# A change to a kernel

A Trainium2 kernel in Tile for eight cores. Each change is traced through the code before it is run; then its result is given, and at the end why.

## The inputs

From the reference program:

~~~python
kernel_name = 'mk_prb_d1_jaxref_r8_8ea115'
_drawn_inputs = setup_float32
def setup_float32(seed: int=0):
    np.random.seed(seed)
    _w = jnp.asarray
    def _L0_attn_setup():
        import jax, jax.numpy as jnp
        import numpy as np
        N_EMBD = 128
        N_HEAD = 16
        HEAD_DIM = N_EMBD // N_HEAD
        LATENT_DIM = N_EMBD // 2
        B, T = (4, 256)
        key = jax.random.key(0)
        ks = jax.random.split(key, 5)
        def init(k, fan_in, fan_out):
            bound = 1.0 / np.sqrt(fan_in)
            return jax.random.uniform(k, (fan_in, fan_out), jnp.float32, -bound, bound)
        return {'x': jax.random.normal(ks[0], (B, T, N_EMBD), jnp.float32), 'Wc_down': init(ks[1], N_EMBD, LATENT_DIM), 'Wq_up': init(ks[2], LATENT_DIM, N_EMBD), 'Wkv_up': init(ks[3], LATENT_DIM, 2 * HEAD_DIM), 'Wc_proj': init(ks[4], N_EMBD, N_EMBD)}
    _L0_attn_in = _L0_attn_setup()
    def _L0_ffn_setup():
        import jax, jax.numpy as jnp
        import numpy as np
        B, S, D, F, E, NS, K = (2, 128, 128, 512, 8, 8, 2)
        FS = F // NS
        key = jax.random.key(0)
        ks = jax.random.split(key, 8)
        scale = 0.02
        return {'hidden_states': jax.random.normal(ks[0], (B, S, D), jnp.float32), 'gate_W': jax.random.normal(ks[1], (E, D), jnp.float32) * scale, 'w1_e': jax.random.normal(ks[2], (E, D, F), jnp.float32) * scale, 'w3_e': jax.random.normal(ks[3], (E, D, F), jnp.float32) * scale, 'w2_e': jax.random.normal(ks[4], (E, F, D), jnp.float32) * scale, 'w1_s': jax.random.normal(ks[5], (NS, D, FS), jnp.float32) * scale, 'w3_s': jax.random.normal(ks[6], (NS, D, FS), jnp.float32) * scale, 'w2_s': jax.random.normal(ks[7], (NS, FS, D), jnp.float32) * scale}
    _L0_ffn_in = _L0_ffn_setup()
    _d = {'L0_attn_x': _L0_attn_in['x'], 'L0_attn_Wc_down': _L0_attn_in['Wc_down'], 'L0_attn_Wq_up': _L0_attn_in['Wq_up'], 'L0_attn_Wkv_up': _L0_attn_in['Wkv_up'], 'L0_attn_Wc_proj': _L0_attn_in['Wc_proj'], 'L0_ffn_gate_W': _L0_ffn_in['gate_W'], 'L0_ffn_w1_e': _L0_ffn_in['w1_e'], 'L0_ffn_w3_e': _L0_ffn_in['w3_e'], 'L0_ffn_w2_e': _L0_ffn_in['w2_e'], 'L0_ffn_w1_s': _L0_ffn_in['w1_s'], 'L0_ffn_w3_s': _L0_ffn_in['w3_s'], 'L0_ffn_w2_s': _L0_ffn_in['w2_s']}
    _x0 = _d['L0_attn_x']
    _d['L0_attn_x'] = jax.random.normal(jax.random.fold_in(jax.random.key(0), 1), (8, 512, 128), dtype=_x0.dtype)
    del _x0
    return _d
def setup_float32(seed=0):
    import zlib
    import numpy as np
    out = dict(_drawn_inputs(seed))
    spreads = {}
    factors = {'L0_attn_Wc_down': 2.803,
     'L0_attn_Wq_up': 8.0,
     'L0_attn_Wkv_up': 2.872,
     'L0_attn_Wc_proj': 2.883,
     'L0_ffn_gate_W': 8.0,
     'L0_ffn_w1_e': 8.0,
     'L0_ffn_w3_e': 8.0,
     'L0_ffn_w2_e': 8.0,
     'L0_ffn_w1_s': 8.0,
     'L0_ffn_w3_s': 8.0,
     'L0_ffn_w2_s': 8.0}
    for name, (base, spread) in spreads.items():
        noise = np.random.default_rng([zlib.crc32(name.encode()), seed]).standard_normal(out[name].shape)
        drawn = base * np.exp(spread * noise) if base else spread * noise
        out[name] = jnp.asarray(drawn.astype(out[name].dtype))
    for name, factor in factors.items():
        out[name] = (out[name] * factor).astype(out[name].dtype)
    return out
def setup_inputs():
    return {k: jnp.asarray(v).astype(jnp.bfloat16) for k, v in setup_float32(0).items()}
~~~

## The kernel

This version passes the check below.

~~~python
import numpy as np
import ml_dtypes
import concourse.bass as bass
import concourse.tile as tile
from concourse import mybir
F32 = mybir.dt.float32
BF = mybir.dt.bfloat16
ALU = mybir.AluOpType
ACTF = mybir.ActivationFunctionType
AX = mybir.AxisListType
CAP = 64
NS = 32
SHIFT = 55.0
SCALE = float(1.0 / np.sqrt(8.0))
def input_shard_spec():
    return {"L0_attn_x": (("core_a", "core_b", "hbm"), None, None)}
def _consts():
    p = np.arange(128)
    c = {}
    c["ident"] = np.eye(128)
    c["kmask"] = (p[:, None] // 8 == np.arange(16)[None, :]).astype(np.float64)
    s = np.arange(NS)
    c["cmask"] = np.where(s[None, :] > p[:, None], -1e30, 0.0)
    c["tri"] = (p[:, None] < p[None, :]).astype(np.float64)
    c["iota"] = np.tile(np.arange(1, CAP + 1), (128, 1))
    c["kone"] = np.tile(((p % 32 == 16) | (p % 32 == 17)).astype(np.float64)[None, :], (128, 1))
    names = list(c)
    offs, o = {}, 0
    for n in names:
        offs[n] = (o, c[n].shape[1])
        o += c[n].shape[1]
    b = np.concatenate([c[n] for n in names], axis=1).astype(ml_dtypes.bfloat16)
    f = np.zeros((128, 2), np.float32)
    f[:, 0] = np.where((p % 32 >= 8) & (p % 32 < 16), -1.0, 0.0)
    f[:, 1] = 1e-5
    return b, f, offs
def kernel(tc, ins, outs):
    nc = tc.nc
    x = ins["L0_attn_x"]
    wd, wq, wkv, wp = (ins["L0_attn_" + n] for n in ("Wc_down", "Wq_up", "Wkv_up", "Wc_proj"))
    gw = ins["L0_ffn_gate_W"]
    w1, w3, w2 = (ins["L0_ffn_" + n] for n in ("w1_e", "w3_e", "w2_e"))
    w1s, w3s, w2s = (ins["L0_ffn_" + n] for n in ("w1_s", "w3_s", "w2_s"))
    out = outs[0]
    cb, cf, offs = _consts()
    cb_d = nc.inline_tensor(cb, name="cb")
    cf_d = nc.inline_tensor(cf, name="cf")
    from contextlib import ExitStack
    es = ExitStack()
    with es:
        cp = es.enter_context(tc.sbuf_pool(name="cp", bufs=1))
        wk = es.enter_context(tc.sbuf_pool(name="wk", bufs=2))
        pp = es.enter_context(tc.sbuf_pool(name="pp", bufs=3))
        ps = es.enter_context(tc.psum_pool(name="ps", bufs=4))
        def m(shape=(128, 512), dt=F32):
            return ps.tile(list(shape), dt, tag="m", name="m")
        def big(shape):
            return ps.tile(list(shape), F32, tag="s2", name="s2", bufs=2)
        x_sb = cp.tile([128, 4, 128], BF, name="x_sb")
        nc.sync.dma_start(out=x_sb[:], in_=x[0].rearrange("(p i) d -> p i d", i=4))
        cbs = cp.tile([128, cb.shape[1]], BF, name="cbs")
        nc.sync.dma_start(out=cbs[:], in_=cb_d[:, :])
        wd_sb = cp.tile([128, 64], BF, name="wd_sb")
        nc.sync.dma_start(out=wd_sb[:], in_=wd[:, :])
        C = {n: cbs[:, o:o + w] for n, (o, w) in offs.items()}
        cfs = cp.tile([128, 2], F32, name="cfs")
        nc.sync.dma_start(out=cfs[:], in_=cf_d[:, :])
        wqkv = cp.tile([64, 144], BF, name="wqkv")
        nc.scalar.dma_start(out=wqkv[:, 0:128], in_=wq[:, :])
        nc.scalar.dma_start(out=wqkv[:, 128:144], in_=wkv[:, :])
        gw_sb = cp.tile([8, 128], BF, name="gw_sb")
        w1s_sb = cp.tile([128, 8, 64], BF, name="w1s_sb")
        w3s_sb = cp.tile([128, 8, 64], BF, name="w3s_sb")
        nc.sync.dma_start(out=w1s_sb[:], in_=w1s.rearrange("n d f -> d n f"))
        nc.sync.dma_start(out=w3s_sb[:], in_=w3s.rearrange("n d f -> d n f"))
        nc.sync.dma_start(out=gw_sb[:], in_=gw[:, :])
        w2s_sb = cp.tile([128, 4, 128], BF, name="w2s_sb")
        nc.sync.dma_start(out=w2s_sb[:], in_=w2s.rearrange("n f d -> (n f) d").rearrange("(p o) d -> p o d", o=4))
        wp_sb = cp.tile([128, 128], BF, name="wp_sb")
        nc.sync.dma_start(out=wp_sb[:], in_=wp[:, :])
        w1_sb = cp.tile([128, 8, 512], BF, name="w1_sb")
        w3_sb = cp.tile([128, 8, 512], BF, name="w3_sb")
        w2_sb = cp.tile([128, 8, 4, 128], BF, name="w2_sb")
        for q in range(4):
            e0, e1 = 2 * q, 2 * q + 2
            nc.sync.dma_start(out=w1_sb[:, e0:e1, :], in_=w1[e0:e1].rearrange("e d f -> d e f"))
            nc.sync.dma_start(out=w3_sb[:, e0:e1, :], in_=w3[e0:e1].rearrange("e d f -> d e f"))
        for q in range(4):
            e0, e1 = 2 * q, 2 * q + 2
            nc.sync.dma_start(out=w2_sb[:, e0:e1, :, :], in_=w2[e0:e1].rearrange("e (p o) d -> p e o d", o=4))
        eps = cp.tile([128, 1], F32, name="eps")
        nc.gpsimd.memset(eps[:], 1e-5)
        scr = cp.tile([128, 2], F32, name="scr")
        nc.vector.memset(scr[:], 1.0)
        nc.scalar.activation(out=scr[:, 0:1], in_=scr[:, 1:2], func=ACTF.Sqrt)
        dummy = cp.tile([128, 512], BF, name="dummy")
        nc.vector.memset(dummy[:], 0.0)
        ones = cp.tile([128, 128], BF, name="ones")
        nc.gpsimd.memset(ones[:], 1.0)
        one = cp.tile([1, 512], BF, name="one")
        nc.vector.memset(one[:], 1.0)
        warm = m()
        for _ in range(9):
            nc.tensor.matmul(warm[:], lhsT=dummy[:, 0:128], rhs=dummy[:], start=True, stop=True)
        negm = cp.tile([128, 4, 16, 32], BF, name="negm")
        nc.gpsimd.memset(negm[:], 0.0)
        nc.gpsimd.memset(negm[:, :, :, 17], -198.0)
        wqst = cp.tile([128, 2, 4, 4, 32], BF, name="wqst")
        nc.vector.memset(wqst[:], 0.0)
        wkst = cp.tile([128, 2, 4, 32], BF, name="wkst")
        nc.vector.memset(wkst[:], 0.0)
        kpad = cp.tile([128, 4, 512], BF, name="kpad")
        nc.gpsimd.memset(kpad[:], 0.0)
        va = cp.tile([128, 4, 9], BF, name="va")
        nc.gpsimd.memset(va[:], 1.0)
        st = cp.tile([128, 4, 6], F32, name="st")
        mv = cp.tile([128, 4, 2], F32, name="mv")
        for i in range(4):
            nc.vector.bn_stats(out=st[:, i, :], in_=x_sb[:, i, :])
        for i in range(4):
            nc.vector.bn_aggr(out=mv[:, i, :], in_=st[:, i, :])
        rstd = cp.tile([128, 4], F32, name="rstd")
        std = cp.tile([128, 4], F32, name="std")
        nc.scalar.activation(out=std[:], in_=mv[:, :, 1], func=ACTF.Sqrt, bias=eps[:], scale=1.0)
        nc.vector.reciprocal(rstd[:], std[:])
        def warmup(n, w=512):
            for _ in range(n):
                nc.tensor.matmul(warm[:, 0:w], lhsT=dummy[:, 0:128], rhs=dummy[:, 0:w], start=True, stop=True)
        wdT_ps = m((64, 128), BF)
        nc.tensor.transpose(wdT_ps[:], wd_sb[:], C["ident"])
        wdT = cp.tile([64, 128], BF, name="wdT")
        nc.scalar.copy(wdT[:], wdT_ps[:])
        warmup(4, 256)
        xnb = cp.tile([128, 4, 128], BF, name="xnb")
        xh = cp.tile([128, 512], BF, name="xh")
        xhp = xh[:].rearrange("c (p i) -> c i p", i=4)
        xts = []
        for ii in range(2):
            xt_ps = m((128, 2, 128), BF)
            xts.append(xt_ps)
            for i in (2 * ii, 2 * ii + 1):
                nc.vector.tensor_scalar(xnb[:, i, :], x_sb[:, i, :], mv[:, i, 0:1], rstd[:, i:i + 1], op0=ALU.subtract, op1=ALU.mult)
                nc.tensor.transpose(xt_ps[:, i % 2, :], xnb[:, i, :], C["ident"])
        warmup(2, 256)
        wf_ps = m((128, 144))
        nc.tensor.matmul(wf_ps[:], lhsT=wdT[:], rhs=wqkv[:], start=True, stop=True)
        wf = cp.tile([128, 2, 144], BF, name="wf")
        nc.scalar.copy(wf[:, 0, :], wf_ps[:])
        wkrep = cp.tile([128, 16, 8], BF, name="wkrep")
        nc.scalar.copy(wkrep[:], wf[:, 0, None, 128:136].to_broadcast([128, 16, 8]))
        for ii in range(2):
            nc.scalar.copy(xhp[:, 2 * ii:2 * ii + 2, :], xts[ii][:])
        q_ps = m()
        nc.tensor.matmul(q_ps[:], lhsT=wf[:, 0, 0:128], rhs=xh[:], start=True, stop=True)
        kr_ps = m((128, NS))
        nc.tensor.matmul(kr_ps[:], lhsT=wkrep[:].rearrange("l h d -> l (h d)"), rhs=xh[:, 0:NS], start=True, stop=True)
        qt = cp.tile([128, 512], BF, name="qt")
        nc.scalar.copy(qt[:], q_ps[:])
        kbd = cp.tile([128, 16, NS], BF, name="kbd")
        nc.vector.tensor_tensor(kbd[:], C["kmask"][:, :, None].to_broadcast([128, 16, NS]),
                                kr_ps[:, None, :].to_broadcast([128, 16, NS]), op=ALU.mult)
        qa = cp.tile([128, 4, 512], BF, name="qa")
        kk = cp.tile([128, 512], BF, name="kk")
        nc.vector.tensor_tensor(wf[:, 1, :], wf_ps[:], wf[:, 0, :], op=ALU.subtract)
        for z in range(2):
            for r in range(2):
                nc.vector.tensor_copy(wkst[:, z, :, 8 * r:8 * r + 8], wf[:, z, None, 128:136].to_broadcast([128, 4, 8]))
                nc.gpsimd.tensor_copy(wqst[:, z, :, :, 8 * r:8 * r + 8], wf[:, z, 0:128].rearrange("l (g j d) -> l g j d", g=4, j=4))
        warmup(3)
        def sample(g):
            sm = m((128, 4, 4, NS))
            for i in range(4):
                nc.tensor.matmul(sm[:, i, :, :], lhsT=qt[:, i * 128:(i + 1) * 128], rhs=kbd[:, 4 * g:4 * g + 4, :], start=True, stop=(i > 0))
                if i == 0:
                    nc.tensor.matmul(sm[:, 0, :, :], lhsT=C["ident"], rhs=C["cmask"][:, None, :].to_broadcast([128, 4, NS]), start=False, stop=True)
            nc.vector.tensor_reduce(out=negm[:, :, 4 * g:4 * g + 4, 16], in_=sm[:], axis=AX.X, op=ALU.max, negate=True)
        def stack(g):
            qg = m()
            for z in range(2):
                nc.tensor.matmul(qg[:], lhsT=wqst[:, z, g, :, :].rearrange("l j c -> l (j c)"), rhs=xh[:], start=(z == 0), stop=False)
            for i in range(4):
                nc.tensor.matmul(qg[:, i * 128:(i + 1) * 128], lhsT=negm[:, i, 4 * g:4 * g + 4, :].rearrange("p j c -> p (j c)"),
                                 rhs=C["ident"], start=False, stop=(i == 3))
            (nc.scalar.copy if g == 0 else nc.vector.tensor_copy)(qa[:, g, :], qg[:])
        sample(0)
        k_ps = big((128, 2, 512))[:, 0, :]
        for z in range(2):
            nc.tensor.matmul(k_ps, lhsT=wkst[:, z, :, :].rearrange("l j c -> l (j c)"), rhs=xh[:], start=(z == 0), stop=False)
        nc.tensor.matmul(k_ps, lhsT=C["kone"][0:1, :], rhs=one[:], start=False, stop=True)
        kh = cp.tile([128, 512], BF, name="kh")
        nc.scalar.copy(kh[:], k_ps)
        nc.scalar.activation(out=scr[:, 0:1], in_=kh[:, 0:1], func=ACTF.Exp)
        warmup(2)
        stack(0)
        nc.vector.scalar_tensor_tensor(kk[:], kh[:], cfs[:, 0:1], k_ps, op0=ALU.mult, op1=ALU.add)
        for j in range(4):
            r = slice(32 * j, 32 * j + 32)
            nc.vector.tensor_copy(kpad[r, j, :], kk[r, :])
        hs = cp.tile([128, 4, 512], BF, name="hs")
        w1f = w1s_sb[:].rearrange("d n f -> d (n f)").rearrange("d (p o) -> d p o", o=4)
        w3f = w3s_sb[:].rearrange("d n f -> d (n f)").rearrange("d (p o) -> d p o", o=4)
        def shared():
            for o in range(4):
                gp, up_ = m(), m()
                nc.tensor.matmul(gp[:], lhsT=w1f[:, :, o], rhs=xh[:], start=True, stop=True)
                nc.tensor.matmul(up_[:], lhsT=w3f[:, :, o], rhs=xh[:], start=True, stop=True)
                th = wk.tile([128, 512], BF, tag="sg", name="sg")
                nc.scalar.activation(out=th[:], in_=gp[:], func=ACTF.Tanh, scale=0.5)
                t = wk.tile([128, 512], BF, tag="st", name="st")
                nc.vector.scalar_tensor_tensor(t[:], th[:], 1.0, gp[:], op0=ALU.add, op1=ALU.mult)
                nc.vector.scalar_tensor_tensor(hs[:, o, :], t[:], 0.03125, up_[:], op0=ALU.mult, op1=ALU.mult)
                yield
        yt = cp.tile([128, 4, 128], BF, name="yt")
        rla = cp.tile([128, 4, 4, 4], F32, name="rla")
        probs = {}
        def scores(g):
            pa, pb = [], []
            probs[g] = (pa, pb, [])
            def score(dst, j, b, t0):
                n = dst.shape[-1]
                nc.tensor.matmul(dst, lhsT=kpad[:, j, b * 128:(b + 1) * 128], rhs=qa[:, g, t0:t0 + n], start=True, stop=True)
            for jp in range(2):
                for kind in range(2):
                    s2 = big((128, 2, 512))
                    for jj in range(2):
                        j = 2 * jp + jj
                        if kind == 0:
                            score(s2[:, jj, :], j, 0, 0)
                        else:
                            score(s2[:, jj, 0:384], j, 1, 128)
                            score(s2[:, jj, 384:512], j, 3, 384)
                    p = pp.tile([128, 2, 512], BF, tag="pa%d" % kind, name="p", bufs=6)
                    nc.scalar.activation(out=p[:], in_=s2[:], func=ACTF.Exp, scale=SCALE)
                    for a in ((0,) if kind == 0 else (0, 384)):
                        nc.gpsimd.affine_select(out=p[:, :, a:a + 128], in_=p[:, :, a:a + 128], compare_op=ALU.is_ge, fill=0.0, base=0,
                                                pattern=[[0, 2], [1, 128]], channel_multiplier=-1)
                    (pa if kind == 0 else pb).append(p)
                    yield
            s2 = big((128, 4, 256))
            for j in range(4):
                score(s2[:, j, :], j, 2, 256)
            pc = pp.tile([128, 4, 256], BF, tag="pc", name="pc", bufs=3)
            nc.scalar.activation(out=pc[:], in_=s2[:], func=ACTF.Exp, scale=SCALE)
            nc.gpsimd.affine_select(out=pc[:, :, 0:128], in_=pc[:, :, 0:128], compare_op=ALU.is_ge, fill=0.0, base=0,
                                    pattern=[[0, 4], [1, 128]], channel_multiplier=-1)
            probs[g][2].append(pc)
            yield
        def attend(g):
            pa, pb, pcs = probs.pop(g)
            y = m((128, 4, 4, 9))
            for j in range(4):
                A, B = pa[j // 2][:, j % 2, :], pb[j // 2][:, j % 2, :]
                for i in range(4):
                    for b in range(i + 1):
                        if b == 0:
                            w = A[:, i * 128:(i + 1) * 128]
                        elif b == 1:
                            w = B[:, (i - 1) * 128:i * 128]
                        elif b == 2:
                            w = pcs[0][:, j, (i - 2) * 128:(i - 1) * 128]
                        else:
                            w = B[:, 384:512]
                        nc.tensor.matmul(y[:, i, j, :], lhsT=w, rhs=va[:, b, :], start=(b == 0), stop=(b == i))
                yield
            rl = rla[:, g, :, :]
            nc.vector.reciprocal(rl, y[:, :, :, 8])
            flg = fl[:, 16 * g:16 * g + 16].rearrange("p (i j) -> p i j", i=4)
            nc.vector.tensor_scalar(flg, rl, 1e34, None, op0=ALU.is_gt)
            nc.vector.scalar_tensor_tensor(flg, rl, 1e-36, flg, op0=ALU.is_lt, op1=ALU.add)
            if g == 3:
                warmup(3)
                nc.tensor.matmul(f_ps, lhsT=ones[:, 0:1], rhs=fl[:], start=True, stop=True)
                nc.vector.tensor_reduce(out=fli[:], in_=f_ps, axis=AX.X, op=ALU.max)
            nc.vector.tensor_tensor(yt[:, :, 32 * g:32 * g + 32].rearrange("p i (j d) -> p i j d", j=4), y[:, :, :, 0:8],
                                    rla[:, g, :, :, None].to_broadcast([128, 4, 4, 8]), op=ALU.mult)
        h = cp.tile([128, 8, 2, 4, 128], BF, name="h")
        obs = cp.tile([128, 4, 4, 128], BF, name="obs")
        w1v = w1_sb[:].rearrange("d e (p o) -> d e p o", o=4)
        w3v = w3_sb[:].rearrange("d e (p o) -> d e p o", o=4)
        fl = cp.tile([128, 96], BF, name="fl")
        fli = cp.tile([1, 1], mybir.dt.int32, name="fli")
        def up(es, hf, silu, tags="m"):
            for n, e in enumerate(es):
                rhs = xg[:, e, 2 * hf:2 * hf + 2, :].rearrange("p i c -> p (i c)")
                if tags[n % len(tags)] == "s":
                    gu = big((128, 2, 4, 128))
                    gu = (gu[:, 0, :, :], gu[:, 1, :, :])
                else:
                    gu = (m((128, 4, 128))[:], m((128, 4, 128))[:])
                for k, w in enumerate((w1v, w3v)):
                    for o in range(4):
                        nc.tensor.matmul(gu[k][:, o, :], lhsT=w[:, e, :, o], rhs=rhs, start=True, stop=True)
                sg = wk.tile([128, 4, 128], BF, tag="sg", name="sg")
                hd = h[:, e, hf, :, :]
                if silu:
                    nc.scalar.activation(out=sg[:], in_=gu[0], func=ACTF.Silu)
                    nc.vector.scalar_tensor_tensor(hd, sg[:], 2.0, gu[1], op0=ALU.mult, op1=ALU.mult)
                else:
                    nc.scalar.activation(out=sg[:], in_=gu[0], func=ACTF.Tanh, scale=0.5)
                    t = wk.tile([128, 4, 128], BF, tag="st", name="st")
                    nc.vector.scalar_tensor_tensor(t[:], sg[:], 1.0, gu[0], op0=ALU.add, op1=ALU.mult)
                    nc.vector.tensor_tensor(hd, t[:], gu[1], op=ALU.mult)
                yield
        def down(hf, qq):
            o_ps = m((128, 2, 2, 128))
            for q in range(2):
                for i in range(2):
                    for o in range(4):
                        for z in range(2):
                            e = 4 * qq + 2 * q + z
                            nc.tensor.matmul(o_ps[64 * z:64 * z + 64, q, i, :], lhsT=h[:, e, hf, o, 64 * i:64 * i + 64], rhs=w2_sb[:, e, o, :], start=(o == 0), stop=(o == 3))
            q0, i0 = 2 * qq, 2 * hf
            nc.vector.tensor_tensor(obs[:, q0:q0 + 2, i0:i0 + 2, :], o_ps[:], gsl[:, q0:q0 + 2, i0:i0 + 2, None].to_broadcast([128, 2, 2, 128]), op=ALU.mult)
        def mix(*its):
            its = list(its)
            while its:
                its = [it for it in its if next(it, "end") != "end"]
        from itertools import chain
        gates = cp.tile([128, 4, 8], BF, name="gates")
        disp = cp.tile([128, 4, 8, CAP], BF, name="disp")
        xg = cp.tile([128, 8, 4, CAP], BF, name="xg")
        cmb = cp.tile([128, 4, 4, 128], BF, name="cmb")
        pos = cp.tile([128, 4, 8], BF, name="pos")
        def route():
            xrT_ps = m((128, 512), BF)
            for i in range(4):
                nc.tensor.transpose(xrT_ps[:, i * 128:(i + 1) * 128], x_sb[:, i, :], C["ident"])
            xrT = cp.tile([128, 512], BF, name="xrT")
            nc.vector.tensor_copy(xrT[:], xrT_ps[:])
            gt_ps = m((128, 8), BF)
            nc.tensor.transpose(gt_ps[:], gw_sb[:], C["ident"][0:8, 0:8])
            gwt = cp.tile([128, 8], BF, name="gwt")
            nc.vector.tensor_copy(gwt[:], gt_ps[:])
            lg_ps = m((128, 5, 8))
            for i in range(4):
                nc.tensor.matmul(lg_ps[:, i, :], lhsT=xrT[:, i * 128:(i + 1) * 128], rhs=gwt[:], start=True, stop=True)
            nc.tensor.matmul(lg_ps[:, 4, :], lhsT=ones[:], rhs=gwt[:], start=True, stop=True)
            gs = cp.tile([128, 4, 8], F32, name="gs")
            nc.vector.tensor_tensor(gs[:], mv[:, :, 0:1].to_broadcast([128, 4, 8]), lg_ps[:, None, 4, :].to_broadcast([128, 4, 8]), op=ALU.mult)
            lg = cp.tile([128, 4, 8], F32, name="lg")
            nc.vector.tensor_tensor(lg[:], lg_ps[:, 0:4, :], gs[:], op=ALU.subtract)
            nc.vector.tensor_tensor(lg[:], lg[:], rstd[:, :, None].to_broadcast([128, 4, 8]), op=ALU.mult)
            top = cp.tile([128, 4, 8], F32, name="top")
            for i in range(4):
                nc.vector.max(out=top[:, i, :], in_=lg[:, i, :])
            sel = cp.tile([128, 4, 8], BF, name="sel")
            nc.vector.tensor_tensor(sel[:], lg[:], top[:, :, 1:2].to_broadcast([128, 4, 8]), op=ALU.is_ge)
            pos_ps = m((128, 4, 8))
            nc.tensor.matmul(pos_ps[:].rearrange("p i e -> p (i e)"), lhsT=C["tri"], rhs=sel[:].rearrange("p i e -> p (i e)"), start=True, stop=True)
            nc.vector.scalar_tensor_tensor(pos[:], pos_ps[:], 1.0, sel[:], op0=ALU.add, op1=ALU.mult)
            ex = cp.tile([128, 4, 8], F32, name="ex")
            nc.vector.tensor_tensor(ex[:], lg[:], top[:, :, 0:1].to_broadcast([128, 4, 8]), op=ALU.subtract)
            nc.scalar.activation(out=ex[:], in_=ex[:], func=ACTF.Exp)
            sume = cp.tile([128, 4], F32, name="sume")
            nc.vector.tensor_reduce(out=sume[:], in_=ex[:], axis=AX.X, op=ALU.add)
            nc.vector.reciprocal(sume[:], sume[:])
            nc.vector.scalar_tensor_tensor(ex[:], ex[:], 0.25, sel[:], op0=ALU.mult, op1=ALU.mult)
            nc.vector.tensor_tensor(gates[:], ex[:], sume[:, :, None].to_broadcast([128, 4, 8]), op=ALU.mult)
        def values():
            v_ps = m((128, 4, 8))
            for i in range(4):
                for z in range(2):
                    nc.tensor.matmul(v_ps[:, i, :], lhsT=xh[:, i * 128:(i + 1) * 128], rhs=wf[:, z, 136:144], start=(z == 0), stop=(z == 1))
            nc.vector.tensor_copy(va[:, :, 0:8], v_ps[:])
        def gather(i):
            nc.vector.tensor_tensor(disp[:, i, :, :], C["iota"][:, None, :].to_broadcast([128, 8, CAP]),
                                    pos[:, i, :, None].to_broadcast([128, 8, CAP]), op=ALU.is_equal)
            xg_ps = m()
            nc.tensor.matmul(xg_ps[:], lhsT=xnb[:, i, :], rhs=disp[:, i, :, :].rearrange("p e c -> p (e c)"), start=True, stop=True)
            nc.vector.tensor_copy(xg[:, :, i, :], xg_ps[:].rearrange("p (e c) -> p e c", e=8))
        gsl = cp.tile([128, 4, 4], F32, name="gsl")
        def slots():
            gs_ps = m((128, 4, 4, 2))
            for i in range(4):
                ct = m((128, 4, 128), BF)
                for q in range(4):
                    d = disp[:, i, 2 * q:2 * q + 2, :].rearrange("p e c -> p (e c)")
                    nc.tensor.transpose(ct[:, q, :], d, C["ident"])
                    nc.tensor.matmul(gs_ps[:, q, i, :], lhsT=d, rhs=gates[:, i, 2 * q:2 * q + 2], start=True, stop=True)
                nc.vector.tensor_copy(cmb[:, i, :, :], ct[:])
                yield
            for z in range(2):
                nc.vector.tensor_copy(gsl[64 * z:64 * z + 64, :, :], gs_ps[64 * z:64 * z + 64, :, :, z])
        s0, s1 = scores(0), scores(1)
        next(s0)
        next(s0)
        route()
        next(s0)
        next(s0)
        sample(1)
        stack(1)
        next(s0)
        next(s1)
        sample(2)
        stack(2)
        next(s1)
        values()
        next(s1)
        sample(3)
        stack(3)
        next(s1)
        gather(0)
        next(s1)
        gather(1)
        nc.vector.tensor_scalar(fl[:, 64:96], pos[:].rearrange("p i e -> p (i e)"), CAP + 0.5, None, op0=ALU.is_gt)
        def gathers():
            for i in (2, 3):
                gather(i)
                yield
        mix(scores(2), shared(), chain(attend(0), gathers()))
        mix(scores(3), up(range(0, 4), 0, False), chain(attend(1), slots()))
        late = tc.manual_schedule(engines={mybir.EngineType.PE, mybir.EngineType.Activation, mybir.EngineType.DVE})
        es.enter_context(late)
        f_ps = big((1, 2, 512))[:, 0, 0:96]
        mid = up(range(4, 8), 0, False, "mms")
        mix(attend(2))
        next(mid)
        mix(attend(3))
        mix(mid)
        down(0, 0)
        bad = nc.values_load(fli[0:1, 0:1], min_val=0, max_val=256)
        with tc.If(bad > 0, preferred_fallthrough_block=False):
            cm = cp.tile([128, 896], BF, name="cm")
            nc.gpsimd.memset(cm[:], 0.0)
            nc.gpsimd.affine_select(out=cm[:], in_=cm[:], compare_op=ALU.is_ge, fill=-1e30, base=384, pattern=[[-1, 896]], channel_multiplier=1)
            kt_ps = m((8, 512))
            for z in range(2):
                nc.tensor.matmul(kt_ps[:], lhsT=wf[:, z, 128:136], rhs=xh[:], start=(z == 0), stop=(z == 1))
            kt = cp.tile([8, 2, 512], BF, name="kt")
            nc.vector.tensor_copy(kt[:, 0, :], kt_ps[:])
            nc.vector.tensor_tensor(kt[:, 1, :], kt_ps[:], kt[:, 0, :], op=ALU.subtract)
            with tc.For_i(0, 16, 1) as hh:
                with tc.For_i(0, 4, 1) as ii:
                    qh_ps = m((8, 128))
                    for z in range(2):
                        nc.tensor.matmul(qh_ps[:], lhsT=wf[:, z, bass.ds(hh * 8, 8)], rhs=xh[:, bass.ds(ii * 128, 128)], start=(z == 0), stop=(z == 1))
                    qh = wk.tile([8, 2, 128], BF, tag="qh", name="qh")
                    nc.vector.tensor_copy(qh[:, 0, :], qh_ps[:])
                    nc.vector.tensor_tensor(qh[:, 1, :], qh_ps[:], qh[:, 0, :], op=ALU.subtract)
                    sc = m()
                    for n, (zq, zk) in enumerate(((0, 0), (0, 1), (1, 0))):
                        nc.tensor.matmul(sc[:], lhsT=qh[:, zq, :], rhs=kt[:, zk, :], start=(n == 0), stop=False)
                    nc.tensor.matmul(sc[:], lhsT=C["ident"], rhs=cm[:, bass.ds(384 - ii * 128, 512)], start=False, stop=True)
                    mx = wk.tile([128, 2], F32, tag="mx", name="mx")
                    nc.vector.tensor_reduce(out=mx[:, 0:1], in_=sc[:], axis=AX.X, op=ALU.max)
                    nc.vector.tensor_scalar(mx[:, 1:2], mx[:, 0:1], -SCALE, None, op0=ALU.mult)
                    pr_ = wk.tile([128, 512], BF, tag="pr", name="pr")
                    nc.scalar.activation(out=pr_[:], in_=sc[:], func=ACTF.Exp, scale=SCALE, bias=mx[:, 1:2])
                    pt_ps = m((128, 512), BF)
                    for b in range(4):
                        nc.tensor.transpose(pt_ps[:, b * 128:(b + 1) * 128], pr_[:, b * 128:(b + 1) * 128], C["ident"])
                    pt = wk.tile([128, 512], BF, tag="pt", name="pt")
                    nc.vector.tensor_copy(pt[:], pt_ps[:])
                    ys = m((128, 9))
                    for b in range(4):
                        nc.tensor.matmul(ys[:], lhsT=pt[:, b * 128:(b + 1) * 128], rhs=va[:, b, :], start=(b == 0), stop=(b == 3))
                    nc.vector.reciprocal(mx[:, 0:1], ys[:, 8:9])
                    nc.vector.tensor_tensor(yt[:, bass.ds(ii, 1), bass.ds(hh * 8, 8)].rearrange("p x d -> p (x d)"), ys[:, 0:8], mx[:, 0:1].to_broadcast([128, 8]), op=ALU.mult)
            rt = cp.tile([128, 4, 128], F32, name="rt")
            nc.vector.memset(rt[:], 0.0)
            with tc.For_i(0, 8, 1) as ee:
                hx = wk.tile([128, 4, 512], BF, tag="hx", name="hx", bufs=1)
                with tc.For_i(0, 4, 1) as oo:
                    gx, ux = m(), m()
                    nc.tensor.matmul(gx[:], lhsT=w1v[:, bass.ds(ee, 1), :, bass.ds(oo, 1)].rearrange("d x p y -> d (x p y)"), rhs=xh[:], start=True, stop=True)
                    nc.tensor.matmul(ux[:], lhsT=w3v[:, bass.ds(ee, 1), :, bass.ds(oo, 1)].rearrange("d x p y -> d (x p y)"), rhs=xh[:], start=True, stop=True)
                    sx = wk.tile([128, 512], BF, tag="sg", name="sg")
                    nc.scalar.activation(out=sx[:], in_=gx[:], func=ACTF.Silu)
                    nc.vector.scalar_tensor_tensor(hx[:, bass.ds(oo, 1), :].rearrange("f x t -> f (x t)"), sx[:], 2.0, ux[:], op0=ALU.mult, op1=ALU.mult)
                hxv = hx[:].rearrange("f o (p i) -> f o p i", i=4)
                with tc.For_i(0, 4, 1) as ii:
                    ox = m((128, 1, 128))
                    for o in range(4):
                        nc.tensor.matmul(ox[:, 0, :], lhsT=hxv[:, o, :, bass.ds(ii, 1)].rearrange("f p x -> f (p x)"), rhs=w2_sb[:, bass.ds(ee, 1), o, :].rearrange("f x d -> f (x d)"), start=(o == 0), stop=(o == 3))
                    tx = wk.tile([128, 1, 128], F32, tag="tx", name="tx", bufs=1)
                    nc.vector.tensor_tensor(tx[:], ox[:], gates[:, bass.ds(ii, 1), bass.ds(ee, 1)].to_broadcast([128, 1, 128]), op=ALU.mult)
                    nc.vector.tensor_tensor(rt[:, bass.ds(ii, 1), :], rt[:, bass.ds(ii, 1), :], tx[:], op=ALU.add)
            nc.vector.tensor_tensor(x_sb[:], x_sb[:], rt[:], op=ALU.add)
            nc.vector.memset(cmb[:], 0.0)
        yT = cp.tile([128, 512], BF, name="yT")
        def turn():
            yT_ps = m((128, 512), BF)
            for i in range(4):
                nc.tensor.transpose(yT_ps[:, i * 128:(i + 1) * 128], yt[:, i, :], C["ident"])
            nc.vector.tensor_copy(yT[:], yT_ps[:])
        yTv = yT[:].rearrange("c (p i) -> c p i", i=4)
        hsv = hs[:].rearrange("f o (p i) -> f o p i", i=4)
        mine = [cp.tile([128, 2, 128], BF, name="mine%d" % z) for z in range(2)]
        every = [cp.tile([128, 8, 256], BF, name="every%d" % z) for z in range(2)]
        outv = out.rearrange("r (p i) d -> p r i d", i=4)
        fins = {}
        def base(z):
            fin = fins[z] = m((128, 2, 128))
            for i in (2 * z, 2 * z + 1):
                f = fin[:, i % 2, :]
                nc.tensor.matmul(f, lhsT=C["ident"], rhs=x_sb[:, i, :], start=(i % 2 == 0), stop=False)
                for o in range(4):
                    nc.tensor.matmul(f, lhsT=hsv[:, o, :, i], rhs=w2s_sb[:, o, :], start=False, stop=False)
                nc.tensor.matmul(f, lhsT=yTv[:, :, i], rhs=wp_sb[:], start=False, stop=False)
        def combine(z, qs):
            for q in qs:
                for i in (2 * z, 2 * z + 1):
                    nc.tensor.matmul(fins[z][:, i % 2, :], lhsT=cmb[:, i, q, :], rhs=obs[:, q, i, :], start=False, stop=(i % 2 == 1 and q == 3))
        def send(z):
            nc.scalar.copy(mine[z][:], fins[z][:])
            cc.remote_dma_broadcast_einops(every[z][:], mine[z][:].rearrange("p i d -> p (i d)"), remote_sem=cc.sems[z], repeat="R p f -> S p R f")
        with tc.collective(replica_groups=[list(range(8))], shared_outs=[e[:] for e in every], sems=2) as cc:
            later = up(range(0, 8), 1, True, "ssm")
            next(later)
            down(0, 1)
            turn()
            next(later)
            next(later)
            base(0)
            combine(0, range(4))
            send(0)
            next(later)
            next(later)
            down(1, 0)
            next(later)
            next(later)
            base(1)
            combine(1, (0, 1))
            next(later)
            down(1, 1)
            combine(1, (2, 3))
            send(1)
            for z in range(2):
                cc.wait_inc(cc.sems[z], 16, acquire=[every[z][:]])
        for z in range(2):
            nc.sync.dma_start(out=outv[:, :, 2 * z:2 * z + 2, :], in_=every[z][:].rearrange("p r (i d) -> p r i d", i=2))
~~~

## The check

Each version is built for the chip and then run in the instruction-level simulator with its race detector on. The run must end, and the outputs must be finite and agree with the reference within bounds. A version can fail by a data race, a semaphore race, a deadlock, NaN or inf, wrong values, a read of memory that it has not written, or a refusal by the build. The simulator fills memory that was never written with NaN and refuses most reads of bytes that still belong to an earlier tile. Tile gives a tile its slot at its first write; tiles of one tag take their slots in the order in which the code first writes them, while other ready work may be reordered; a deadlock over slots is found when the kernel is built. The race detector takes semaphore waits and drains, with what follows from them, as order. Queue order serves between TensorE's matmuls and transposes, except in the row-tile case below; on another engine it does not order a compute instruction's write after an earlier compute instruction's read, whatever the distance. It also counts as data races, when nothing orders them, two engines on one PSUM bank and 32-partition quadrant, reads included; two matmuls from different row tiles of one tiling mode into one bank and quadrant; and two Pool instructions in which different Q7 cores both read or both write the same 16 partitions, the cores being counted from each operand's start partition. A wait on an engine's compute instruction covers its earlier compute instructions. Most reads of SBUF or PSUM bytes last written under another tensor's name are refused, padding included.

## Change 1, to the kernel above

~~~diff
--- before.py
+++ after.py
@@ -204,7 +204,7 @@
                 gp, up_ = m(), m()
                 nc.tensor.matmul(gp[:], lhsT=w1f[:, :, o], rhs=xh[:], start=True, stop=True)
                 nc.tensor.matmul(up_[:], lhsT=w3f[:, :, o], rhs=xh[:], start=True, stop=True)
-                th = wk.tile([128, 512], BF, tag="sg", name="sg")
+                th = wk.tile([128, 512], BF, tag="sg", name="sg", bufs=3)
                 nc.scalar.activation(out=th[:], in_=gp[:], func=ACTF.Tanh, scale=0.5)
                 t = wk.tile([128, 512], BF, tag="st", name="st")
                 nc.vector.scalar_tensor_tensor(t[:], th[:], 1.0, gp[:], op0=ALU.add, op1=ALU.mult)
@@ -267,10 +267,7 @@
             flg = fl[:, 16 * g:16 * g + 16].rearrange("p (i j) -> p i j", i=4)
             nc.vector.tensor_scalar(flg, rl, 1e34, None, op0=ALU.is_gt)
             nc.vector.scalar_tensor_tensor(flg, rl, 1e-36, flg, op0=ALU.is_lt, op1=ALU.add)
-            if g == 3:
-                warmup(3)
-                nc.tensor.matmul(f_ps, lhsT=ones[:, 0:1], rhs=fl[:], start=True, stop=True)
-                nc.vector.tensor_reduce(out=fli[:], in_=f_ps, axis=AX.X, op=ALU.max)
+            yield
             nc.vector.tensor_tensor(yt[:, :, 32 * g:32 * g + 32].rearrange("p i (j d) -> p i j d", j=4), y[:, :, :, 0:8],
                                     rla[:, g, :, :, None].to_broadcast([128, 4, 4, 8]), op=ALU.mult)
         h = cp.tile([128, 8, 2, 4, 128], BF, name="h")
@@ -279,27 +276,31 @@
         w3v = w3_sb[:].rearrange("d e (p o) -> d e p o", o=4)
         fl = cp.tile([128, 96], BF, name="fl")
         fli = cp.tile([1, 1], mybir.dt.int32, name="fli")
+        def unit(e, hf, silu, tag="m"):
+            rhs = xg[:, e, 2 * hf:2 * hf + 2, :].rearrange("p i c -> p (i c)")
+            if tag == "s":
+                gu = big((128, 2, 4, 128))
+                gu = (gu[:, 0, :, :], gu[:, 1, :, :])
+            else:
+                gu = (m((128, 4, 128))[:], m((128, 4, 128))[:])
+            for k, w in enumerate((w1v, w3v)):
+                for o in range(4):
+                    nc.tensor.matmul(gu[k][:, o, :], lhsT=w[:, e, :, o], rhs=rhs, start=True, stop=True)
+            sg = wk.tile([128, 4, 128], BF, tag="sg", name="sg", bufs=3)
+            hd = h[:, e, hf, :, :]
+            nc.scalar.activation(out=sg[:], in_=gu[0], func=ACTF.Silu if silu else ACTF.Tanh, scale=1.0 if silu else 0.5)
+            yield
+            if silu:
+                nc.vector.scalar_tensor_tensor(hd, sg[:], 2.0, gu[1], op0=ALU.mult, op1=ALU.mult)
+            else:
+                t = wk.tile([128, 4, 128], BF, tag="st", name="st")
+                nc.vector.scalar_tensor_tensor(t[:], sg[:], 1.0, gu[0], op0=ALU.add, op1=ALU.mult)
+                yield
+                nc.vector.tensor_tensor(hd, t[:], gu[1], op=ALU.mult)
         def up(es, hf, silu, tags="m"):
             for n, e in enumerate(es):
-                rhs = xg[:, e, 2 * hf:2 * hf + 2, :].rearrange("p i c -> p (i c)")
-                if tags[n % len(tags)] == "s":
-                    gu = big((128, 2, 4, 128))
-                    gu = (gu[:, 0, :, :], gu[:, 1, :, :])
-                else:
-                    gu = (m((128, 4, 128))[:], m((128, 4, 128))[:])
-                for k, w in enumerate((w1v, w3v)):
-                    for o in range(4):
-                        nc.tensor.matmul(gu[k][:, o, :], lhsT=w[:, e, :, o], rhs=rhs, start=True, stop=True)
-                sg = wk.tile([128, 4, 128], BF, tag="sg", name="sg")
-                hd = h[:, e, hf, :, :]
-                if silu:
-                    nc.scalar.activation(out=sg[:], in_=gu[0], func=ACTF.Silu)
-                    nc.vector.scalar_tensor_tensor(hd, sg[:], 2.0, gu[1], op0=ALU.mult, op1=ALU.mult)
-                else:
-                    nc.scalar.activation(out=sg[:], in_=gu[0], func=ACTF.Tanh, scale=0.5)
-                    t = wk.tile([128, 4, 128], BF, tag="st", name="st")
-                    nc.vector.scalar_tensor_tensor(t[:], sg[:], 1.0, gu[0], op0=ALU.add, op1=ALU.mult)
-                    nc.vector.tensor_tensor(hd, t[:], gu[1], op=ALU.mult)
+                for _ in unit(e, hf, silu, tags[n % len(tags)]):
+                    pass
                 yield
         def down(hf, qq):
             o_ps = m((128, 2, 2, 128))
@@ -408,16 +409,29 @@
                 gather(i)
                 yield
         mix(scores(2), shared(), chain(attend(0), gathers()))
-        mix(scores(3), up(range(0, 4), 0, False), chain(attend(1), slots()))
-        late = tc.manual_schedule(engines={mybir.EngineType.PE, mybir.EngineType.Activation, mybir.EngineType.DVE})
-        es.enter_context(late)
+        mix(scores(3), up(range(0, 2), 0, False), chain(attend(1), slots()))
+        mix(attend(2))
+        es.enter_context(tc.manual_schedule(engines={mybir.EngineType.PE, mybir.EngineType.Activation, mybir.EngineType.DVE}))
+        def end(it):
+            for _ in it:
+                pass
+        ua = unit(2, 0, False, "m")
+        next(ua)
+        at = attend(3)
+        for _ in range(4):
+            next(at)
+        next(ua)
+        ub = unit(3, 0, False, "s")
+        next(ub)
+        next(at)
+        end(ua)
+        warmup(4)
         f_ps = big((1, 2, 512))[:, 0, 0:96]
-        mid = up(range(4, 8), 0, False, "mms")
-        mix(attend(2))
-        next(mid)
-        mix(attend(3))
-        mix(mid)
-        down(0, 0)
+        nc.tensor.matmul(f_ps, lhsT=ones[:, 0:1], rhs=fl[:], start=True, stop=True)
+        nc.vector.tensor_reduce(out=fli[:], in_=f_ps, axis=AX.X, op=ALU.max)
+        end(at)
+        end(ub)
+        end(unit(4, 0, False, "m"))
         bad = nc.values_load(fli[0:1, 0:1], min_val=0, max_val=256)
         with tc.If(bad > 0, preferred_fallthrough_block=False):
             cm = cp.tile([128, 896], BF, name="cm")
@@ -464,7 +478,7 @@
                     gx, ux = m(), m()
                     nc.tensor.matmul(gx[:], lhsT=w1v[:, bass.ds(ee, 1), :, bass.ds(oo, 1)].rearrange("d x p y -> d (x p y)"), rhs=xh[:], start=True, stop=True)
                     nc.tensor.matmul(ux[:], lhsT=w3v[:, bass.ds(ee, 1), :, bass.ds(oo, 1)].rearrange("d x p y -> d (x p y)"), rhs=xh[:], start=True, stop=True)
-                    sx = wk.tile([128, 512], BF, tag="sg", name="sg")
+                    sx = wk.tile([128, 512], BF, tag="sg", name="sg", bufs=3)
                     nc.scalar.activation(out=sx[:], in_=gx[:], func=ACTF.Silu)
                     nc.vector.scalar_tensor_tensor(hx[:, bass.ds(oo, 1), :].rearrange("f x t -> f (x t)"), sx[:], 2.0, ux[:], op0=ALU.mult, op1=ALU.mult)
                 hxv = hx[:].rearrange("f o (p i) -> f o p i", i=4)
@@ -505,23 +519,26 @@
             nc.scalar.copy(mine[z][:], fins[z][:])
             cc.remote_dma_broadcast_einops(every[z][:], mine[z][:].rearrange("p i d -> p (i d)"), remote_sem=cc.sems[z], repeat="R p f -> S p R f")
         with tc.collective(replica_groups=[list(range(8))], shared_outs=[e[:] for e in every], sems=2) as cc:
-            later = up(range(0, 8), 1, True, "ssm")
-            next(later)
+            end(unit(5, 0, True, "s"))
+            end(unit(6, 0, True, "s"))
+            turn()
+            down(0, 0)
+            end(unit(7, 0, True, "m"))
+            end(unit(0, 1, True, "s"))
+            end(unit(1, 1, True, "s"))
+            base(0)
             down(0, 1)
-            turn()
-            next(later)
-            next(later)
-            base(0)
+            end(unit(2, 1, True, "s"))
+            end(unit(3, 1, True, "m"))
             combine(0, range(4))
             send(0)
-            next(later)
-            next(later)
+            end(unit(4, 1, True, "s"))
+            end(unit(5, 1, True, "s"))
             down(1, 0)
-            next(later)
-            next(later)
+            end(unit(6, 1, True, "s"))
+            end(unit(7, 1, True, "s"))
             base(1)
             combine(1, (0, 1))
-            next(later)
             down(1, 1)
             combine(1, (2, 3))
             send(1)
~~~

### Trace

1. Hunks in the diff's order.
 - `th` in `shared()`: tag "sg" gets `bufs=3`.
 - `attend`: the `g == 3` block (warmup, `f_ps` matmul, `fli` reduce) goes and a `yield` stands there for every g.
 - `unit` takes over `up`'s body, with a yield after the activation and, for Tanh, one after `t`. `up` drains `unit`.
 - Main sequence: `up(range(0, 2))` in the third mix, `attend(2)` ahead of `manual_schedule`, units 2 and 3 woven with `attend(3)`, then `f_ps`, `fli`, unit 4. `down(0, 0)` leaves the place before the `If`.
 - `sx`: `bufs=3`.
 - Collective: units 5 to 7 of half 0 and 0 to 7 of half 1, `turn`, the downs, bases and combines reordered.

2. Space. "sg" is [128, 512] BF, 1 KiB per partition, so a third buffer adds 1 KiB. All three users of the tag now name 3. Growth is small and no other tag grows. PSUM: "m" 4 slots of one bank and "s2" 2 slots of two banks make 8 banks, as before.

3. The new yield in `attend`. A generator now gives 4 yields for j and one after the flags; the `yt` product follows on the sixth call. `mix` runs each iterator until "end", so for g = 0, 1, 2 the product is always traced. For g = 3, four `next(at)` cover j = 0..3, the fifth reaches the flags, and `end(at)` runs the product. Every column group of `yt` is traced before the `If` and before `turn()`.

4. Is `fl` complete when it is read? `f_ps` takes all 96 columns. Columns 0–47 come from attend 0, 1, 2; 48–63 from the fifth `next(at)`; 64–95 from the `tensor_scalar` after `gather(1)`. The matmul `rhs=fl[:]` stands after that fifth call. `f_ps` is assigned on the line above its matmul, and no `attend` names it any more. The reduce reads only `[:, 0, 0:96]` on one partition, exactly what the matmul wrote. `fli` is written before `values_load`.

5. "m" slots, early mixes. `warm` is written by later `warmup` calls, so it holds one slot until `warmup(4)`. Does the longer life of `y` starve anything?
 - Second mix, round 2: `warm` + `y` + `gp` + `up_` = 4. `gp` and `up_` are consumed within their own step, and `y`'s remaining writers need no new slot.
 - Rounds 5 and 6: `shared` has no o left; `y` is flagged, then finished, and only then does `gathers` take one `xg_ps`.
 - Third mix, rounds 1 and 2: units 0 and 1 take two slots each beside `warm` and `y`: 4, and each unit is drained before its yield.
 - `slots` starts after `y` is consumed: `warm`, `ct`, `gs_ps`, with at most one further `ct`: 4.
 No slot waits for a release that lies behind its own writer.

6. "m" slots, woven part. `mix(attend(2))` is fully traced, so its `y` can be released by ops that precede.
 - `next(ua)`: `gu` takes 2, with `warm` 3.
 - `attend(3)`: `y` makes 4.
 - `ub` takes "s" instead, so no fifth "m" tile is asked for.
 - `next(at)` reads `y`, and `end(ua)` releases unit 2's two tiles.
 - `warmup(4)` writes the existing `warm`; `end(at)` frees `y`.
 - Unit 4 then asks for 2, when all earlier holders have ended.
 Could the fixed engine order form a circle? PE: unit 2, y, unit 3, warm, f. ACT: Tanh of 2, Tanh of 3. DVE: `t` of 2, flags, product of 2, `fli`, `yt`, unit 3's two ops. Each waits only on an item earlier in this common order, so there is no cycle.

7. "s2", "sg" and "st" in that part. `ub` holds one s2 and `f_ps` the other; the score tiles before them end with their Exp reads. "sg": units 2 and 3 take one tile each, at most 2 of 3. "st": `t` of unit 2 ends at `end(ua)` before unit 3's `t`; 2 slots suffice.

8. Could the split `unit` put two engines on one bank? `gu[0]` and `gu[1]` are [128, 4, 128] F32, 2 KiB each, one bank apiece, in "s" as the two halves of a two-bank tile. ACT reads `gu[0]`; the DVE read of `gu[0]` needs `sg`, which ACT makes; the product needs `t`. In the Silu form DVE reads `gu[1]` after `sg`. Tile orders PE's fill against each reader in the same tile, and the Trainium skill's PSUM page makes a collision a matter of bank and quadrant, so halves in different banks may proceed. Each DVE op here has one PSUM input at most.

9. Arithmetic. Tanh gives (tanh(g/2) + 1)·g·u, which is 2·silu(g)·u; Silu gives silu(g)·2·u. Units 5, 6 and 7 of half 0 change formula but not value beyond rounding. `scale=1.0` is Silu's plain input.

10. `h` before `down`. `down(0, 0)` needs e 0–3, half 0: units 0, 1 in the mix and 2, 3 woven. `down(0, 1)` needs 4–7: unit 4 before the `If`, 5, 6 ahead of `turn`, 7 ahead of `base(0)`. `down(1, 0)` needs 0–3 of half 1: 0, 1, 2, 3 all traced before it. `down(1, 1)` needs 4–7: 4, 5, 6, 7 traced. The count is 8 per half, none missing or doubled.

11. `obs` before `combine`. `combine(0, range(4))` follows `down(0, 0)` and `down(0, 1)`. `combine(1, (0, 1))` follows `down(1, 0)`, and `(2, 3)` follows `down(1, 1)`. Moving `down(0, 0)` past the `If` matters only if the branch runs: it zeroes `cmb` and adds `rt` to `x_sb`, and touches neither `gsl`, `h` nor `obs`, so the late write of `obs` is multiplied by zero there as well.

12. "m" in the collective. `turn` 1, `down(0, 0)` 1, unit 7 two, each ending in turn. From `base(0)` on, `fins[0]` stays: + `o_ps` of `down(0, 1)` + two of unit (3, 1) = 4, and `o_ps` ends earlier anyway. `fins[1]` + `o_ps` is 2. `base(0)` reads `yT`, copied by `turn`. Does an interleaved start flag break the open `fins` group? By the Trainium skill's PSUM page a first matmul clears one bank's bits over its quadrants; `down` and the units write other tiles, each with banks of its own, so the `fins` bits stand. Within `fins`, the only start is on the even i, as before.

13. Sending. `send(0)` and `send(1)` occur once each, after their last `combine`; `cc.wait_inc` still awaits 16 on each semaphore. No increment or wait is altered. The inside of the collective helper is not printed, and its calls keep their arguments.

14. Forecast. No fault was found. The riskiest place is the full use of four "m" slots (`warm`, unit 2's pair, `y` of `attend(3)`); it closes with `ub = unit(3, 0, False, "s")`, which takes no fifth, and with `end(ua)`, whose inputs all precede it. The version should pass.

Verdict before the run: it passes the check (chance of passing: 88 in 100).

### Result

The version passed the check.

## Why change 1 passed

A near version read memory that it had not written, or went out of bounds:

~~~text
concourse.bass_interp.WorkerFailure: Worker process crashed during simulation: 1 (exit code 1), 2 (exit code 1), 3 (exit code 1), 4 (exit code 1), 5 (exit code 1), 6 (exit code 1), 7 (exit code 1), 8 (exit code 1)
Worker 1 raised RuntimeError: Attempt to read data for sbuf tensor fl_274 (id: 48) accessed memory that's partially uninitialized
(The other workers' errors are in this exception's `raised`, and on stderr.)
~~~

From that version to this one:

~~~diff
--- before.py
+++ after.py
@@ -263,5 +263,4 @@
                         nc.tensor.matmul(y[:, i, j, :], lhsT=w, rhs=va[:, b, :], start=(b == 0), stop=(b == i))
                 yield
-            yield
             rl = rla[:, g, :, :]
             nc.vector.reciprocal(rl, y[:, :, :, 8])
@@ -420,5 +419,6 @@
         next(ua)
         at = attend(3)
-        next(at)
+        for _ in range(4):
+            next(at)
         next(ua)
         ub = unit(3, 0, False, "s")
~~~

The tightest spot is the matmul `nc.tensor.matmul(f_ps, lhsT=ones[:, 0:1], rhs=fl[:], start=True, stop=True)`, which reads all 96 columns of `fl`. Columns 48–63 are written only by `attend(3)`, now a generator advanced by hand. It yields once per `j`, four times, and then once after the flags, so the flags are traced on the fifth call. `for _ in range(4):` around `next(at)` and the single later `next(at)` make five, before the read.

In the near version a bare `yield` stood before `rl = rla[:, g, :, :]`, which put the flags on the sixth call, and `next(at)` stood twice before the matmul. The generator had then reached only `j` = 1; the flags were traced later by `end(at)`. The message, a partially uninitialized read of `fl_274`, matches those 16 columns; it names no instruction, but the only other read of `fl`, in the `scalar_tensor_tensor` of `attend`, takes columns that the line above it has just written, so the reader was this matmul. Each edit alone still falls short: five calls of six, or two of five (not run).

The rule comes from the check and the message: a matmul like this one may not read unwritten memory. That the read comes before the write follows from the order in which the code issues them: Tile keeps a write behind an earlier-traced read of the same bytes.

On a chip. No chip run of this version is shown, and a pass in the simulator leaves that open.

The trace in hindsight. No conclusion proved false here. Steps 1 and 5 only number the `mix` calls one too high: `up(range(0, 2), 0, False)` stands in the second call, and `shared()` with `attend(0)` in the first. Step 4 decided it, with the call count of step 3: four yields for `j`, flags on the fifth `next(at)`, the `yt` product on the sixth. Recounted, 48 columns from `attend` 0 to 2, 16 from `attend(3)` and 32 from `pos` give the 96 read. The slot sums of steps 5, 6 and 12 also recount to at most four "m" tiles, and the pass settles that the build found no cycle. Step 13 left the collective helper unseen and rested only on its unchanged arguments; the pass shows no fault there in the simulator. Step 14 ranked the "m" slots riskiest; the near version failed at the flags instead, a place step 4 had closed.

To carry over. When inline code becomes a hand-advanced generator, count its yields and the `next` calls traced before each reader, and check that every column the reader takes is written by then.
